# On-chip spreading of the lookup ids by TensorE in place of per-table broadcast DMAs, with the bottom feature moved to the last slot

A Trainium2 kernel in raw Bass, reviewed for correctness before it was run.

## The reference

~~~python
import numpy as np
import jax
import jax.numpy as jnp
def _softmax(x, axis=-1):
    return jax.nn.softmax(x, axis=axis)
def _gelu(x):
    return jax.nn.gelu(x, approximate=True)
def _silu(x):
    return jax.nn.silu(x)
def _sigmoid(x):
    return jax.nn.sigmoid(x)
def _layernorm(x, axis=-1, eps=1e-05):
    m = jnp.mean(x, axis=axis, keepdims=True)
    v = jnp.var(x, axis=axis, keepdims=True)
    return (x - m) / jnp.sqrt(v + eps)
def _scatter_add(tgt, idx, src, axis=0):
    return tgt.at[idx].add(src)
def _segment_sum(src, seg, n):
    return jax.ops.segment_sum(src, seg, n)
kernel_name = 'mk_dlrm_tower_d1_rec_r8_547c8e'
def setup_inputs(seed: int=0):
    np.random.seed(seed)
    _w = jnp.asarray
    def _rec_inputs():
        import jax
        import jax.numpy as jnp
        _tk = jax.random.key(seed)
        ids = jnp.stack([jax.random.randint(jax.random.fold_in(_tk, 200 + f), (512,), 0, v, jnp.int32) for f, v in enumerate([125000, 1000, 1000, 12500, 1000, 12500, 12500, 12500, 1250, 12500, 12500, 12500, 1250, 1250, 12500, 1250, 1000, 1000, 1000, 1250, 1000, 1000, 1250, 1250, 1000, 1000])], axis=1)
        tbl_0 = 0.05 * jax.random.normal(jax.random.fold_in(_tk, 500 + 0), (125000, 128), jnp.float32)
        tbl_1 = 0.05 * jax.random.normal(jax.random.fold_in(_tk, 500 + 1), (1000, 128), jnp.float32)
        tbl_2 = 0.05 * jax.random.normal(jax.random.fold_in(_tk, 500 + 2), (1000, 128), jnp.float32)
        tbl_3 = 0.05 * jax.random.normal(jax.random.fold_in(_tk, 500 + 3), (12500, 128), jnp.float32)
        tbl_4 = 0.05 * jax.random.normal(jax.random.fold_in(_tk, 500 + 4), (1000, 128), jnp.float32)
        tbl_5 = 0.05 * jax.random.normal(jax.random.fold_in(_tk, 500 + 5), (12500, 128), jnp.float32)
        tbl_6 = 0.05 * jax.random.normal(jax.random.fold_in(_tk, 500 + 6), (12500, 128), jnp.float32)
        tbl_7 = 0.05 * jax.random.normal(jax.random.fold_in(_tk, 500 + 7), (12500, 128), jnp.float32)
        tbl_8 = 0.05 * jax.random.normal(jax.random.fold_in(_tk, 500 + 8), (1250, 128), jnp.float32)
        tbl_9 = 0.05 * jax.random.normal(jax.random.fold_in(_tk, 500 + 9), (12500, 128), jnp.float32)
        tbl_10 = 0.05 * jax.random.normal(jax.random.fold_in(_tk, 500 + 10), (12500, 128), jnp.float32)
        tbl_11 = 0.05 * jax.random.normal(jax.random.fold_in(_tk, 500 + 11), (12500, 128), jnp.float32)
        tbl_12 = 0.05 * jax.random.normal(jax.random.fold_in(_tk, 500 + 12), (1250, 128), jnp.float32)
        tbl_13 = 0.05 * jax.random.normal(jax.random.fold_in(_tk, 500 + 13), (1250, 128), jnp.float32)
        tbl_14 = 0.05 * jax.random.normal(jax.random.fold_in(_tk, 500 + 14), (12500, 128), jnp.float32)
        tbl_15 = 0.05 * jax.random.normal(jax.random.fold_in(_tk, 500 + 15), (1250, 128), jnp.float32)
        tbl_16 = 0.05 * jax.random.normal(jax.random.fold_in(_tk, 500 + 16), (1000, 128), jnp.float32)
        tbl_17 = 0.05 * jax.random.normal(jax.random.fold_in(_tk, 500 + 17), (1000, 128), jnp.float32)
        tbl_18 = 0.05 * jax.random.normal(jax.random.fold_in(_tk, 500 + 18), (1000, 128), jnp.float32)
        tbl_19 = 0.05 * jax.random.normal(jax.random.fold_in(_tk, 500 + 19), (1250, 128), jnp.float32)
        tbl_20 = 0.05 * jax.random.normal(jax.random.fold_in(_tk, 500 + 20), (1000, 128), jnp.float32)
        tbl_21 = 0.05 * jax.random.normal(jax.random.fold_in(_tk, 500 + 21), (1000, 128), jnp.float32)
        tbl_22 = 0.05 * jax.random.normal(jax.random.fold_in(_tk, 500 + 22), (1250, 128), jnp.float32)
        tbl_23 = 0.05 * jax.random.normal(jax.random.fold_in(_tk, 500 + 23), (1250, 128), jnp.float32)
        tbl_24 = 0.05 * jax.random.normal(jax.random.fold_in(_tk, 500 + 24), (1000, 128), jnp.float32)
        tbl_25 = 0.05 * jax.random.normal(jax.random.fold_in(_tk, 500 + 25), (1000, 128), jnp.float32)
        _rk = jax.random.fold_in(_tk, 7)
        r_bottom_output = -0.000520686 + 1.00062 * jax.random.normal(jax.random.fold_in(_rk, 101), (512, 128), jnp.float32)
        W_top1 = 0.0456912 * jax.random.normal(jax.random.fold_in(_tk, 801), (479, 512), jnp.float32)
        W_top2 = 0.0441942 * jax.random.normal(jax.random.fold_in(_tk, 802), (512, 256), jnp.float32)
        W_top3 = 0.0625 * jax.random.normal(jax.random.fold_in(_tk, 803), (256, 1), jnp.float32)
        b_top1 = jnp.zeros((512,), jnp.float32)
        b_top2 = jnp.zeros((256,), jnp.float32)
        return (r_bottom_output, ids, tbl_0, tbl_1, tbl_2, tbl_3, tbl_4, tbl_5, tbl_6, tbl_7, tbl_8, tbl_9, tbl_10, tbl_11, tbl_12, tbl_13, tbl_14, tbl_15, tbl_16, tbl_17, tbl_18, tbl_19, tbl_20, tbl_21, tbl_22, tbl_23, tbl_24, tbl_25, W_top1, b_top1, W_top2, b_top2, W_top3)
    r_bottom_output, ids, tbl_0, tbl_1, tbl_2, tbl_3, tbl_4, tbl_5, tbl_6, tbl_7, tbl_8, tbl_9, tbl_10, tbl_11, tbl_12, tbl_13, tbl_14, tbl_15, tbl_16, tbl_17, tbl_18, tbl_19, tbl_20, tbl_21, tbl_22, tbl_23, tbl_24, tbl_25, W_top1, b_top1, W_top2, b_top2, W_top3 = _rec_inputs()
    def _L0_rec_setup():
        import jax, jax.numpy as jnp
        import numpy as np
        NUM_FEATURES = 27
        _TRIU_I, _TRIU_J = np.triu_indices(NUM_FEATURES, k=1)
        key = jax.random.key(seed)
        k1, k2 = jax.random.split(key)
        bottom_output = jax.random.normal(k1, (2048, 128), dtype=jnp.float32)
        embeddings = jax.random.normal(k2, (2048, 26, 128), dtype=jnp.float32)
        return {'bottom_output': bottom_output, 'embeddings': embeddings}
    _L0_rec_all = _L0_rec_setup()
    _L0_rec_in = {k: v for k, v in _L0_rec_all.items() if k in ()}
    del _L0_rec_all
    return {'r_bottom_output': r_bottom_output, 'ids': ids, 'tbl_0': tbl_0, 'tbl_1': tbl_1, 'tbl_2': tbl_2, 'tbl_3': tbl_3, 'tbl_4': tbl_4, 'tbl_5': tbl_5, 'tbl_6': tbl_6, 'tbl_7': tbl_7, 'tbl_8': tbl_8, 'tbl_9': tbl_9, 'tbl_10': tbl_10, 'tbl_11': tbl_11, 'tbl_12': tbl_12, 'tbl_13': tbl_13, 'tbl_14': tbl_14, 'tbl_15': tbl_15, 'tbl_16': tbl_16, 'tbl_17': tbl_17, 'tbl_18': tbl_18, 'tbl_19': tbl_19, 'tbl_20': tbl_20, 'tbl_21': tbl_21, 'tbl_22': tbl_22, 'tbl_23': tbl_23, 'tbl_24': tbl_24, 'tbl_25': tbl_25, 'W_top1': W_top1, 'b_top1': b_top1, 'W_top2': W_top2, 'b_top2': b_top2, 'W_top3': W_top3}
def reference(r_bottom_output, ids, tbl_0, tbl_1, tbl_2, tbl_3, tbl_4, tbl_5, tbl_6, tbl_7, tbl_8, tbl_9, tbl_10, tbl_11, tbl_12, tbl_13, tbl_14, tbl_15, tbl_16, tbl_17, tbl_18, tbl_19, tbl_20, tbl_21, tbl_22, tbl_23, tbl_24, tbl_25, W_top1, b_top1, W_top2, b_top2, W_top3):
    import jax
    import jax.numpy as jnp
    def _L0_rec_ref(bottom_output, embeddings):
        import jax, jax.numpy as jnp
        import numpy as np
        NUM_FEATURES = 27
        _TRIU_I, _TRIU_J = np.triu_indices(NUM_FEATURES, k=1)
        all_emb = jnp.concatenate([bottom_output[:, None, :], embeddings], axis=1)
        gram = jnp.einsum('bfd,bgd->bfg', all_emb, all_emb)
        return gram[:, _TRIU_I, _TRIU_J]
    e = jnp.stack([tbl_0[ids[:, 0]], tbl_1[ids[:, 1]], tbl_2[ids[:, 2]], tbl_3[ids[:, 3]], tbl_4[ids[:, 4]], tbl_5[ids[:, 5]], tbl_6[ids[:, 6]], tbl_7[ids[:, 7]], tbl_8[ids[:, 8]], tbl_9[ids[:, 9]], tbl_10[ids[:, 10]], tbl_11[ids[:, 11]], tbl_12[ids[:, 12]], tbl_13[ids[:, 13]], tbl_14[ids[:, 14]], tbl_15[ids[:, 15]], tbl_16[ids[:, 16]], tbl_17[ids[:, 17]], tbl_18[ids[:, 18]], tbl_19[ids[:, 19]], tbl_20[ids[:, 20]], tbl_21[ids[:, 21]], tbl_22[ids[:, 22]], tbl_23[ids[:, 23]], tbl_24[ids[:, 24]], tbl_25[ids[:, 25]]], axis=1)
    z = _L0_rec_ref(r_bottom_output, e)
    z = z.reshape(z.shape[0], -1)
    h = jnp.concatenate([z, r_bottom_output], axis=1)
    h = jnp.maximum(h @ W_top1 + b_top1, 0.0)
    h = jnp.maximum(h @ W_top2 + b_top2, 0.0)
    y = h @ W_top3
    return y
_drawn_inputs = setup_inputs
def setup_inputs(seed=0):
    import zlib
    import numpy as np
    out = dict(_drawn_inputs(seed))
    spreads = {'b_top1': (0.0, 0.1), 'b_top2': (0.0, 0.1)}
    factors = {}
    for name, (base, spread) in spreads.items():
        noise = np.random.default_rng([zlib.crc32(name.encode()), seed]).standard_normal(out[name].shape)
        drawn = base * np.exp(spread * noise) if base else spread * noise
        out[name] = jnp.asarray(drawn.astype(out[name].dtype))
    for name, factor in factors.items():
        out[name] = (out[name] * factor).astype(out[name].dtype)
    return out
~~~

## The kernel before

This version passed the check below.

~~~python
from contextlib import ExitStack
import concourse.bass as bass
from concourse import mybir
F32 = mybir.dt.float32
F32R = mybir.dt.float32r
I32 = mybir.dt.int32
ALU = mybir.AluOpType
ACT = mybir.ActivationFunctionType
B = 512
D = 128
TABLES = 26
NF = TABLES + 1
LANES = 128
TILES = B // LANES
Q = 4
QP = 32
FP = 28
U = LANES // Q
LOOKED_UP = [1, 2, 4, 8, 16, 17, 12, 18, 20, 13, 21, 24, 15, 25]
LONG = [8, 12, 13, 15]
NL = len(LOOKED_UP)
GATHERED = [i for i in range(TABLES) if i not in LOOKED_UP]
NG = len(GATHERED)
SLOTS = [0] + [i + 1 for i in GATHERED + LOOKED_UP]
GROUP = 4
GROUPS = [range(a, min(a + GROUP, NG + 1)) for a in range(1, NG + 1, GROUP)]
TURNS = len(GROUPS)
KP = 125
KCS = (8, 10)
MAX_KC = max(KCS)
MAX_HALF = MAX_KC // 2
SPREAD = 112
DELTAS = NF // 2
ZG = 9
ZC = NF // ZG
ZK = ZG * DELTAS
H1, H2 = 512, 256
M1, M2 = H1 // 128, H2 // 128
UNIT = 16
UNITS = U // UNIT
STEPS = 4
STEP = U // STEPS
BANKS = 2
GPS = 3
TOP = 3
LOOK = 4
WARM_UP = 3
WARM_ON = 4
OH_RING = 4
HL_RING = 2
RAW_RING = 3
ID_RING = 4
FAR_RING = 3
def slot_of(j):
    return 1 + NG + j
def chunks(j):
    return KCS[1] if LOOKED_UP[j] in LONG else KCS[0]
def by_act(j):
    return j == 0 or LOOKED_UP[j] in LONG
def act_made(j):
    return sum(by_act(i) for i in range(j + 1))
def row_column(j, c):
    return (KCS[0] if LOOKED_UP[j] in LONG else 0) + c
def work_order():
    order = []
    behind = {1: (0, 0), 3: (0, 1), 4: (0, 2), 6: (1, 0), 7: (1, 1), 9: (1, 2), 10: (2, 0), 12: (2, 1), 13: (2, 2)}
    order += [("compare", 0, 0)]
    for j in range(NL):
        if j + 1 < NL:
            order.append(("compare", j + 1, 0))
        order.append(("look", j, 0))
        if j in behind:
            order.append(("turn", *behind[j]))
    order += [("bottom", 0, 0), ("bottom", 0, 1),
              ("gram", 0, 0), ("turn", 3, 0), ("gram", 0, 1), ("bottom", 1, 0), ("gram", 0, 2), ("turn", 3, 1), ("gram", 0, 3),
              ("gram", 1, 0), ("turn", 3, 2), ("gram", 1, 1), ("pairs", 0, 0), ("gram", 1, 2),
              ("l1", 0, 0), ("l1", 0, 1), ("gram", 1, 3), ("l1", 0, 2), ("l1", 0, 3), ("bottom", 1, 1),
              ("gram", 2, 0), ("l2", 0, 0), ("gram", 2, 1), ("l2", 0, 1), ("pairs", 1, 0), ("bottom", 2, 0),
              ("gram", 2, 2), ("l1", 1, 0), ("l1", 1, 1), ("gram", 2, 3), ("l1", 1, 2), ("l1", 1, 3), ("bottom", 2, 1),
              ("gram", 3, 0), ("l2", 1, 0), ("gram", 3, 1), ("pairs", 2, 0), ("l2", 1, 1), ("l3", 0, 0),
              ("gram", 3, 2), ("l1", 2, 0), ("l1", 2, 1), ("gram", 3, 3), ("l1", 2, 2), ("l1", 2, 3),
              ("bottom", 3, 0), ("bottom", 3, 1), ("l3", 1, 0), ("l2", 2, 0), ("l2", 2, 1), ("pairs", 3, 0),
              ("l3", 2, 0), ("l1", 3, 0), ("l1", 3, 1), ("l1", 3, 2), ("l1", 3, 3), ("l2", 3, 0), ("l2", 3, 1),
              ("l3", 3, 0)]
    return order
ORDER = work_order()
USES = [s for s in ORDER if s[0] in ("turn", "pairs", "l2", "l3")]
def bank(step, i, part=0):
    return USES.index((step, i, part)) % BANKS
def gram_bank(t, unit):
    return (UNITS * t + unit) % GPS
def top_bank(n):
    return GPS + n % TOP
def paired(j):
    return j % 2 == 1
def turn_count(t, g):
    return TURNS * t + g + 1
def tower(nc, bottom, ids, ids_t, tables, w1, b1, w2, b2, w3, out):
    ctx = ExitStack()
    with ctx:
        def sb(name, shape, dt=F32):
            return ctx.enter_context(nc.sbuf_tensor(name, shape, dt))
        def sem(name):
            return ctx.enter_context(nc.semaphore(name))
        with (nc.sbuf_tensor("far", [KP, FAR_RING, B], F32) as far,
              nc.sbuf_tensor("away", [KP, B], F32) as away,
              nc.sbuf_tensor("first_i", [1, B], I32) as first_i,
              nc.sbuf_tensor("ones", [1, 128], F32R) as ones):
            pass
        gram = sb("gram", [128, 2, NF, U])
        pairs = sb("pairs", [128, NF - 1 + DELTAS, QP])
        first_f = sb("first_f", [1, B], F32R)
        ids_sb = sb("ids_sb", [128, TILES * TABLES], I32)
        bot = sb("bot", [128, B])
        rows = sb("rows", [128, TILES, NG, D])
        emb = sb("emb", [128, TILES, LANES, FP])
        z = sb("z", [128, NF * DELTAS])
        zt = sb("zt", [ZK, 2, ZC, LANES])
        h1 = sb("h1", [128, 2, M1, LANES])
        h2 = sb("h2", [128, 2, M2, LANES])
        y = sb("y", [1, B])
        raw = sb("raw", [KP, RAW_RING, MAX_KC * D])
        hi = sb("hi", [KP, HL_RING, MAX_KC * D], F32R)
        lo = sb("lo", [KP, HL_RING, MAX_KC * D], F32R)
        ids_b = sb("ids_b", [128, ID_RING, B], I32)
        onehot = sb("onehot", [KP, OH_RING, MAX_HALF, B], F32R)
        row_i = sb("row_i", [KP, sum(KCS)], I32)
        row_f = sb("row_f", [KP, sum(KCS)])
        scrap = sb("scrap", [KP, 1])
        neg_row = sb("neg_row", [KP, sum(KCS)])
        ident = sb("ident", [128, 128])
        w1z = sb("w1z", [ZK, ZC, H1])
        w1b = sb("w1b", [128, H1])
        w2_sb = sb("w2_sb", [128, M1, H2])
        w3_sb = sb("w3_sb", [128, M2])
        b1_sb = sb("b1_sb", [128, M1])
        b2_sb = sb("b2_sb", [128, M2])
        ring = ctx.enter_context(nc.psum_tensor("ring", [128, BANKS, 512], F32))
        acc = ctx.enter_context(nc.psum_tensor("acc", [128, GPS + TOP, 512], F32))
        ids_in = sem("ids_in")
        bot_in = sem("bot_in")
        w_in = sem("w_in")
        first_raw_in = sem("first_raw_in")
        raw_in = [sem(f"raw_in{k}") for k in range(RAW_RING)]
        idb_in = [sem(f"idb_in{k}") for k in range(ID_RING)]
        rows_in = [[sem(f"rows_in{t}_{g}") for g in range(TURNS)] for t in range(TILES)]
        out_done = sem("out_done")
        ident_set = sem("ident_set")
        ones_set = sem("ones_set")
        row_set = sem("row_set")
        row_ready = sem("row_ready")
        hi_ready = sem("hi_ready")
        lo_ready = sem("lo_ready")
        first_in = sem("first_in")
        first_ready = sem("first_ready")
        ids_spread = sem("ids_spread")
        far_ready = sem("far_ready")
        away_ready = sem("away_ready")
        oh_dve = sem("oh_dve")
        oh_act = sem("oh_act")
        oh_used = sem("oh_used")
        turned = sem("turned")
        emb_look = sem("emb_look")
        emb_bot = sem("emb_bot")
        emb_turned = sem("emb_turned")
        gram_done = sem("gram_done")
        cut_act = sem("cut_act")
        cut_dve = sem("cut_dve")
        pairs_ready = sem("pairs_ready")
        z_ready = sem("z_ready")
        pairs_done = sem("pairs_done")
        zt_ready = sem("zt_ready")
        l1_done = sem("l1_done")
        h1_ready = sem("h1_ready")
        l2_done = sem("l2_done")
        h2_act = sem("h2_act")
        h2_dve = sem("h2_dve")
        l3_done = sem("l3_done")
        y_ready = sem("y_ready")
        block = ctx.enter_context(nc.Block())
        @block.sync
        def _(sp):
            def load_ids(j):
                if j >= ID_RING:
                    if j == ID_RING:
                        sp.wait_ge(oh_dve, 2)
                    else:
                        sp.wait_ge(far_ready, j - ID_RING)
                sp.dma_start(ids_b[:, j % ID_RING, :],
                             ids_t[j:j + 1, :].broadcast_to([128, B])).then_inc(idb_in[j % ID_RING], 16)
            def load_rows(j, c0, c1, landed):
                table = tables[LOOKED_UP[j]].rearrange("(p k) d -> p (k d)", k=chunks(j))
                for p0, p1 in ((0, SPREAD), (SPREAD, KP)):
                    sp.dma_start(raw[p0:p1, j % RAW_RING, c0 * D:c1 * D],
                                 table[p0:p1, c0 * D:c1 * D]).then_inc(landed, 16)
            sp.dma_start(first_i[:], ids_t[0:1, :]).then_inc(first_in, 16)
            load_rows(0, 0, chunks(0) // 2, first_raw_in)
            load_ids(0)
            load_rows(0, chunks(0) // 2, chunks(0), raw_in[0])
            for j in range(1, NL):
                load_ids(j)
                if j >= RAW_RING:
                    sp.wait_ge(lo_ready, 2 * (j - RAW_RING + 1))
                load_rows(j, 0, chunks(j), raw_in[j % RAW_RING])
                if j == NL // 2 - 2:
                    sp.dma_start(bot[:], bottom).then_inc(bot_in, 16)
            sp.dma_start(w1z[:], w1[0:ZC * ZK, :].rearrange("(c k) n -> k c n", c=ZC)).then_inc(w_in, 16)
            sp.dma_start(w1b[:], w1[ZC * ZK:, :]).then_inc(w_in, 16)
            sp.dma_start(w2_sb[:], w2.rearrange("(c k) n -> k c n", c=M1)).then_inc(w_in, 16)
            sp.dma_start(w3_sb[:], w3).then_inc(w_in, 16)
            sp.dma_start(b1_sb[:], b1).then_inc(w_in, 16)
            sp.dma_start(b2_sb[:], b2).then_inc(w_in, 16)
            for t in range(TILES):
                sp.wait_ge(y_ready, t + 1)
                sp.dma_start(out[t * LANES:(t + 1) * LANES, :].rearrange("b o -> o b"),
                             y[:, t * LANES:(t + 1) * LANES]).then_inc(out_done, 16)
            sp.wait_ge(out_done, 16 * TILES)
        @block.gpsimd
        def _(pool):
            for a, n in ((0, KCS[0]), (KCS[0], KCS[1])):
                nc.gpsimd.iota(row_i[:, a:a + n], pattern=[[1, n]], base=0, channel_multiplier=n).then_inc(row_set, 1)
            pool.wait_ge(ones_set, 1)
            nc.gpsimd.affine_select(out=ident[:], in_=ident[:], compare_op=ALU.is_equal, fill=0.0, base=0,
                                    pattern=[[-1, 128]], channel_multiplier=1).then_inc(ident_set, 1)
            pool.wait_ge(ids_in, 16)
            for t in range(TILES):
                for g, slots in enumerate(GROUPS):
                    for slot in slots:
                        table = GATHERED[slot - 1]
                        col = t * TABLES + table
                        nc.gpsimd.indirect_dma_start(
                            out=rows[:, t, slot - 1, :], out_offset=None, in_=tables[table],
                            in_offset=bass.IndirectOffsetOnAxis(ap=ids_sb[:, col:col + 1], axis=0),
                        ).then_inc(rows_in[t][g], 16)
        @block.scalar
        def _(act):
            def split(j, half=0):
                if j >= HL_RING:
                    act.wait_ge(oh_used, 2 * (j - HL_RING + 1))
                if j == 0:
                    each = chunks(0) // 2 * D
                    act.wait_ge(raw_in[0] if half else first_raw_in, 32)
                    part = slice(half * each, (half + 1) * each)
                    nc.scalar.copy(hi[:, 0, part], raw[:, 0, part]).then_inc(hi_ready, 1)
                    return
                act.wait_ge(raw_in[j % RAW_RING], 32 * (j // RAW_RING + 1))
                nc.scalar.copy(hi[:, j % HL_RING, 0:chunks(j) * D], raw[:, j % RAW_RING, 0:chunks(j) * D]
                               ).then_inc(hi_ready, 2)
            def difference(j):
                act.wait_ge(idb_in[j % ID_RING], 16 * (j // ID_RING + 1))
                if j > FAR_RING:
                    act.wait_ge(oh_dve, 2 * (j - FAR_RING + 1))
                c = row_column(j, 0)
                nc.scalar.activation(far[:, j % FAR_RING, :], ids_b[0:KP, j % ID_RING, :], ACT.Identity,
                                     bias=neg_row[:, c:c + 1]).then_inc(far_ready, 1)
            act.dma_start(ids_sb[:], ids).then_inc(ids_in, 16)
            act.wait_ge(row_ready, 2)
            nc.scalar.activation(scrap[:], neg_row[:, 0:1], ACT.Abs)
            for step, t, part in ORDER:
                if step == "compare":
                    if t == 0:
                        split(0, 0)
                        act.wait_ge(ids_spread, 2)
                    elif t < HL_RING:
                        split(t)
                    if by_act(t):
                        if t:
                            act.wait_ge(oh_act, act_made(t - 1))
                        c = row_column(t, 0)
                        if t:
                            act.wait_ge(far_ready, t)
                            nc.scalar.activation(away[:], far[:, t % FAR_RING, :], ACT.Abs).then_inc(away_ready, 1)
                        else:
                            nc.scalar.activation(away[:], acc[0:KP, LOOK + 1, :], ACT.Abs, bias=neg_row[:, c:c + 1]
                                                 ).then_inc(away_ready, 1)
                        act.wait_ge(away_ready, act_made(t))
                        n = 2 * t
                        if n >= OH_RING:
                            act.wait_ge(oh_used, n - OH_RING + 1)
                        nc.scalar.activation(onehot[:, n % OH_RING, 0, :], away[:], ACT.Relu,
                                             bias=1.0, scale=-1.0).then_inc(oh_act, 1)
                    if t == 0:
                        split(0, 1)
                    if t + 1 < NL:
                        difference(t + 1)
                elif step == "look":
                    if t + HL_RING < NL:
                        split(t + HL_RING)
                    first, n = (t - 1, 2) if paired(t) else (t, 1)
                    if paired(t) or t == NL - 1:
                        act.wait_ge(oh_used, 2 * (t + 1))
                        b = first % LOOK
                        nc.scalar.copy(emb[:, :, :, slot_of(first):slot_of(first) + n],
                                       acc[:, b:b + n, :].rearrange("d j (t p) -> d t p j", t=TILES)
                                       ).then_inc(emb_look, n)
                    if t == NL // 2:
                        act.wait_ge(bot_in, 16)
                        nc.scalar.copy(emb[:, :, :, 0].rearrange("d t (u q) -> d t q u", q=Q),
                                       bot[:].rearrange("d (t q u) -> d t q u", t=TILES, q=Q)).then_inc(emb_bot, 1)
                elif step == "turn":
                    act.wait_ge(turned, turn_count(t, part))
                    b = bank(step, t, part)
                    slots = GROUPS[part]
                    n = len(slots)
                    nc.scalar.copy(emb[:, t, :, slots[0]:slots[0] + n],
                                   ring[:, b, 0:n * LANES].rearrange("d (p f) -> d p f", f=n)
                                   ).then_inc(emb_turned, 1)
                elif step == "gram":
                    if part != STEPS // UNITS - 1:
                        continue
                    if t >= 2:
                        act.wait_ge(pairs_ready, 2 * (t - 1))
                    act.wait_ge(gram_done, t * UNITS + 1)
                    nc.scalar.copy(gram[:, t % 2, :, 0:UNIT].rearrange("p g u -> p u g"),
                                   acc[:, gram_bank(t, 0), 0:UNIT * NF].rearrange("p (u g) -> p u g", g=NF)
                                   ).then_inc(cut_act, 1)
                elif step == "pairs":
                    if t >= 2:
                        act.wait_ge(l1_done, 2 * (t - 1))
                    act.wait_ge(pairs_done, t + 1)
                    b = bank(step, t)
                    nc.scalar.copy(zt[:, t % 2, :, :], ring[0:ZK, b, 0:ZC * LANES].rearrange("k (c p) -> k c p", c=ZC)
                                   ).then_inc(zt_ready, 1)
                elif step == "l1":
                    if t == 0:
                        act.wait_ge(w_in, 16 * 6)
                    if t >= 2:
                        act.wait_ge(l2_done, M2 * (t - 1))
                    half, m = divmod(part, M1 // 2)
                    if m == 0:
                        continue
                    act.wait_ge(l1_done, 2 * t + half + 1)
                    for n in range(M1 // 2):
                        m = M1 // 2 * half + n
                        nc.scalar.activation(h1[:, t % 2, m, :], acc[:, top_bank(2 * t + half), n * LANES:(n + 1) * LANES],
                                             ACT.Relu, bias=b1_sb[:, m:m + 1]).then_inc(h1_ready, 1)
                elif step == "l2":
                    if t >= 2:
                        act.wait_ge(l3_done, t - 1)
                    if t == TILES - 1 and part == 1:
                        continue
                    b = bank(step, t, part)
                    act.wait_ge(l2_done, M2 * t + part + 1)
                    nc.scalar.activation(h2[:, t % 2, part, :], ring[:, b, 0:LANES], ACT.Relu,
                                         bias=b2_sb[:, part:part + 1]).then_inc(h2_act, 1)
                elif step == "l3":
                    b = bank(step, t)
                    act.wait_ge(l3_done, t + 1)
                    nc.scalar.copy(y[0:1, t * LANES:(t + 1) * LANES], ring[0:1, b, 0:LANES]).then_inc(y_ready, 1)
        @block.vector
        def _(dve):
            nc.vector.memset(ident[:], 1.0).then_inc(ones_set, 1)
            nc.vector.memset(ones[:].bitcast(F32), 1.0).then_inc(first_ready, 1)
            dve.wait_ge(row_set, 2)
            nc.vector.tensor_copy(row_f[:], row_i[:]).then_inc(row_ready, 1)
            nc.vector.tensor_scalar(neg_row[:], row_i[:], -1.0, None, ALU.mult).then_inc(row_ready, 1)
            dve.wait_ge(first_in, 16)
            nc.vector.tensor_copy(first_f[:], first_i[:]).then_inc(first_ready, 1)
            dve.wait_ge(row_ready, 2)
            def rest(t, start, end, halves):
                dve.wait_ge(hi_ready, 2 if end == chunks(t) * D and t == 0 else 2 * t + halves)
                if t >= HL_RING:
                    dve.wait_ge(oh_used, 2 * (t - HL_RING + 1))
                nc.vector.tensor_tensor(lo[:, t % HL_RING, start:end], raw[:, t % RAW_RING, start:end],
                                        hi[:, t % HL_RING, start:end].bitcast(F32),
                                        ALU.subtract).then_inc(lo_ready, halves)
            for step, t, part in ORDER:
                if step == "compare":
                    if t == 0:
                        dve.wait_ge(ids_spread, 1)
                    else:
                        dve.wait_ge(far_ready, t)
                    for half in range(2):
                        n = 2 * t + half
                        if n >= OH_RING:
                            dve.wait_ge(oh_used, n - OH_RING + 1)
                        if n == 1:
                            dve.wait_ge(idb_in[0], 16)
                        of = far[:, t % FAR_RING, :] if t else ids_b[0:KP, 0, :] if half else acc[0:KP, LOOK, :]
                        for k in range(1 if by_act(t) and half == 0 else 0, chunks(t) // 2):
                            c = half * chunks(t) // 2 + k
                            number = float(c) if t else row_f[:, row_column(0, c):row_column(0, c) + 1]
                            ins = nc.vector.tensor_scalar(onehot[:, n % OH_RING, k, :], of, number, None, ALU.is_equal)
                        ins.then_inc(oh_dve, 1)
                        if t == 0:
                            rest(0, half * chunks(0) // 2 * D, (half + 1) * chunks(0) // 2 * D, 1)
                        elif half == 0:
                            rest(t, 0, chunks(t) * D, 2)
                elif step == "gram":
                    if part != STEPS - 1:
                        continue
                    if t >= 2:
                        dve.wait_ge(pairs_ready, 2 * (t - 1))
                    dve.wait_ge(gram_done, t * UNITS + 2)
                    nc.vector.tensor_copy(gram[:, t % 2, :, UNIT:2 * UNIT].rearrange("p g u -> p u g"),
                                          acc[:, gram_bank(t, 1), 0:UNIT * NF].rearrange("p (u g) -> p u g", g=NF)
                                          ).then_inc(cut_dve, 1)
                    dve.wait_ge(cut_dve, t + 1)
                    dve.wait_ge(cut_act, t + 1)
                    if t:
                        dve.wait_ge(z_ready, t)
                    nc.vector.transpose(pairs[:, 0:NF - 1, :], gram[:, t % 2, 1:NF, :]).then_inc(pairs_ready, 1)
                    nc.vector.transpose(pairs[:, NF - 1:, :], gram[:, t % 2, 0:DELTAS, :]).then_inc(pairs_ready, 1)
                    dve.wait_ge(pairs_ready, 2 * (t + 1))
                    if t:
                        dve.wait_ge(pairs_done, t)
                    start = pairs[:, 0, 0:1]
                    picked = bass.AP(start.tensor, start.offset, [list(start.ap[0]), [QP + 1, NF], [QP, DELTAS]])
                    nc.vector.tensor_copy(z[:].rearrange("p (g e) -> p g e", g=NF), picked).then_inc(z_ready, 1)
                elif step == "l2" and (t, part) == (TILES - 1, 1):
                    dve.wait_ge(w_in, 16 * 6)
                    dve.wait_ge(l3_done, t - 1)
                    b = bank(step, t, 1)
                    dve.wait_ge(l2_done, M2 * t + 2)
                    nc.vector.tensor_scalar(h2[:, t % 2, 1, :], ring[:, b, 0:LANES],
                                            b2_sb[:, 1:2], 0.0, ALU.add, ALU.max).then_inc(h2_dve, 1)
        @block.tensor
        def _(pe):
            def wait_emptied(step, t, part=0):
                n = USES.index((step, t, part))
                if n < BANKS:
                    return
                was, i, g = USES[n - BANKS]
                if was == "turn":
                    pe.wait_ge(emb_turned, turn_count(i, g))
                elif was == "pairs":
                    pe.wait_ge(zt_ready, i + 1)
                elif was == "l2":
                    pe.wait_ge(h2_act, M2 * i + g + 1)
                elif was == "l3":
                    pe.wait_ge(y_ready, i + 1)
            def warm(count):
                for n in range(count):
                    nc.tensor.matmul(acc[:, 0, 0:LANES], ident[:], ident[:], start=True, stop=True)
            pe.wait_ge(ident_set, 1)
            warm(WARM_UP)
            for step, t, part in ORDER:
                b = bank(step, t, part) if step in ("turn", "pairs", "l2", "l3") else None
                if step == "compare":
                    if t > 0:
                        continue
                    pe.wait_ge(first_ready, 2)
                    for n in range(2):
                        nc.tensor.matmul(acc[:, LOOK + n, :], ones[:], first_f[:], start=True, stop=True
                                         ).then_inc(ids_spread, 1)
                    warm(WARM_ON)
                elif step == "look":
                    if t >= LOOK:
                        pe.wait_ge(emb_look, (t - LOOK) // 2 * 2 + 2)
                    for half in range(2):
                        n = 2 * t + half
                        pe.wait_ge(oh_dve, n + 1)
                        pe.wait_ge(hi_ready, n + 1)
                        for part_of in (hi, lo):
                            if part_of is lo:
                                pe.wait_ge(lo_ready, n + 1)
                            each = chunks(t) // 2
                            for i in range(each):
                                k = (i + 1) % each if half == 0 and by_act(t) else i
                                c = each * half + k
                                if part_of is hi and c == 0 and by_act(t):
                                    pe.wait_ge(oh_act, act_made(t))
                                mm = nc.tensor.matmul(acc[:, t % LOOK, :], part_of[:, t % HL_RING, c * D:(c + 1) * D],
                                                      onehot[:, n % OH_RING, k, :],
                                                      start=(half == 0 and i == 0 and part_of is hi),
                                                      stop=(half == 1 and i == each - 1 and part_of is lo))
                        mm.then_inc(oh_used, 1)
                elif step == "turn":
                    wait_emptied(step, t, part)
                    slots = GROUPS[part]
                    pe.wait_ge(rows_in[t][part], 16 * len(slots))
                    turn = ring[:, b, 0:len(slots) * LANES].rearrange("d (p f) -> d p f", f=len(slots))
                    for n, slot in enumerate(slots):
                        mm = nc.tensor.transpose(turn[:, :, n], rows[:, t, slot - 1, :],
                                                 ident[:])
                    mm.then_inc(turned, 1)
                elif step == "gram":
                    unit, rest = divmod(part, STEPS // UNITS)
                    if part == 0:
                        if t == 0:
                            pe.wait_ge(emb_bot, 1)
                            pe.wait_ge(emb_look, NL)
                        pe.wait_ge(emb_turned, turn_count(t, TURNS - 1))
                    n = UNITS * t + unit
                    if n >= GPS and rest == 0:
                        i, half = divmod(n - GPS, UNITS)
                        pe.wait_ge(cut_dve if half else cut_act, i + 1)
                    for k in range(rest * STEP, (rest + 1) * STEP):
                        for q in range(Q):
                            one = emb[:, t, Q * (UNIT * unit + k) + q, 0:NF]
                            mm = nc.tensor.matmul(acc[QP * q:QP * q + NF, gram_bank(t, unit), k * NF:(k + 1) * NF],
                                                  one, one, start=True, stop=True)
                    if rest == STEPS // UNITS - 1:
                        mm.then_inc(gram_done, 1)
                elif step == "pairs":
                    wait_emptied(step, t)
                    pe.wait_ge(z_ready, t + 1)
                    for c in range(ZC):
                        mm = nc.tensor.transpose(ring[0:ZK, b, c * LANES:(c + 1) * LANES],
                                                 z[:, c * ZK:(c + 1) * ZK], ident[:])
                    mm.then_inc(pairs_done, 1)
                elif step == "bottom":
                    if t == 0 and part == 0:
                        pe.wait_ge(w_in, 16 * 6)
                        pe.wait_ge(emb_look, NL // LOOK * LOOK)
                    n = 2 * t + part
                    if n >= TOP:
                        pe.wait_ge(h1_ready, M1 // 2 * (n - TOP + 1))
                    for m in range(M1 // 2):
                        c = M1 // 2 * part + m
                        nc.tensor.matmul(acc[:, top_bank(n), m * LANES:(m + 1) * LANES], w1b[:, c * 128:(c + 1) * 128],
                                         bot[:, t * LANES:(t + 1) * LANES], start=(m == 0), stop=False)
                elif step == "l1":
                    half, m = divmod(part, M1 // 2)
                    if part == 0:
                        pe.wait_ge(zt_ready, t + 1)
                    for c in range(ZC):
                        mm = nc.tensor.matmul(acc[:, top_bank(2 * t + half), m * LANES:(m + 1) * LANES],
                                              w1z[:, c, part * 128:(part + 1) * 128], zt[:, t % 2, c, :],
                                              start=False, stop=(m == M1 // 2 - 1 and c == ZC - 1))
                    if part % 2:
                        mm.then_inc(l1_done, 1)
                elif step == "l2":
                    wait_emptied(step, t, part)
                    for k in range(M1):
                        if part == 0:
                            pe.wait_ge(h1_ready, M1 * t + k + 1)
                        mm = nc.tensor.matmul(ring[:, b, 0:LANES], w2_sb[:, k, part * 128:(part + 1) * 128],
                                              h1[:, t % 2, k, :], start=(k == 0), stop=(k == M1 - 1))
                    mm.then_inc(l2_done, 1)
                elif step == "l3":
                    wait_emptied(step, t)
                    for k in range(M2):
                        if t == TILES - 1 and k == 1:
                            pe.wait_ge(h2_dve, 1)
                        else:
                            pe.wait_ge(h2_act, M2 * t + k + 1)
                        mm = nc.tensor.matmul(ring[0:1, b, 0:LANES], w3_sb[:, k:k + 1], h2[:, t % 2, k, :],
                                              start=(k == 0), stop=(k == M2 - 1))
                    mm.then_inc(l3_done, 1)
def pair_rows():
    rows = []
    for g in range(NF):
        for delta in range(1, DELTAS + 1):
            i, j = sorted((SLOTS[g], SLOTS[(g + delta) % NF]))
            rows.append(i * (2 * NF - i - 1) // 2 + j - i - 1)
    return rows
def kernel(**inputs):
    import numpy as np
    import concourse.bacc as bacc
    from concourse.bass_utils import run_bass_kernel_spmd
    nc = bacc.Bacc("TRN2", target_bir_lowering=False, num_devices=1)
    arrays = {}
    def given(name, array):
        array = np.ascontiguousarray(array)
        arrays[name] = array
        return nc.dram_tensor(name, array.shape, mybir.dt.from_np(array.dtype), kind="ExternalInput").ap()
    w1 = np.asarray(inputs["W_top1"])
    order = pair_rows() + list(range(NF * DELTAS, w1.shape[0]))
    ids = np.asarray(inputs["ids"]).reshape(TILES, Q, U, TABLES).transpose(0, 2, 1, 3).reshape(TILES, LANES, TABLES)
    bottom_d = given("bottom_t", np.asarray(inputs["r_bottom_output"]).T)
    ids_d = given("ids", ids.transpose(1, 0, 2).reshape(LANES, TILES * TABLES))
    ids_t_d = given("ids_t", ids.reshape(B, TABLES).T[LOOKED_UP])
    tables_d = [given(f"tbl_{i}", inputs[f"tbl_{i}"]) for i in range(TABLES)]
    w1_d = given("w1", w1[order])
    b1_d = given("b1", np.asarray(inputs["b_top1"]).reshape(M1, 128).T)
    w2_d = given("w2", inputs["W_top2"])
    b2_d = given("b2", np.asarray(inputs["b_top2"]).reshape(M2, 128).T)
    w3_d = given("w3", np.asarray(inputs["W_top3"]).reshape(M2, 128).T)
    out_d = nc.dram_tensor("out", (B, 1), F32, kind="ExternalOutput").ap()
    tower(nc, bottom_d, ids_d, ids_t_d, tables_d, w1_d, b1_d, w2_d, b2_d, w3_d, out_d)
    return run_bass_kernel_spmd(nc, [arrays], core_ids=[0]).results[0]["out"]
~~~

## The change

The version before loads the ids of each looked-up table with a DMA that repeats one row over 128 partitions. This version loads all 14 id rows once into `idt_i`, converts them to `idt`, and lets TensorE spread row j over the partitions, from j = 1 on with a one-column selector from `pick`, into PSUM banks that no lookup is using at that time. ScalarE then subtracts the row number straight from PSUM into the `far` ring, for table 0 as well. The feature order is also shifted so that gathered tables take slots 0 to 11, looked-up tables 12 to 25 and the bottom output slot 26.

~~~diff
--- before.py
+++ after.py
@@ -20,11 +20,11 @@
 LONG = [8, 12, 13, 15]
 NL = len(LOOKED_UP)
 GATHERED = [i for i in range(TABLES) if i not in LOOKED_UP]
 NG = len(GATHERED)
-SLOTS = [0] + [i + 1 for i in GATHERED + LOOKED_UP]
+SLOTS = [i + 1 for i in GATHERED + LOOKED_UP] + [0]
 GROUP = 4
-GROUPS = [range(a, min(a + GROUP, NG + 1)) for a in range(1, NG + 1, GROUP)]
+GROUPS = [range(a, min(a + GROUP, NG)) for a in range(0, NG, GROUP)]
 TURNS = len(GROUPS)
 KP = 125
 KCS = (8, 10)
 MAX_KC = max(KCS)
@@ -48,14 +48,15 @@
 WARM_ON = 4
 OH_RING = 4
 HL_RING = 2
 RAW_RING = 3
-ID_RING = 4
 FAR_RING = 3
 def slot_of(j):
-    return 1 + NG + j
+    return NG + j
 def chunks(j):
     return KCS[1] if LOOKED_UP[j] in LONG else KCS[0]
+def spread_bank(j):
+    return LOOK - 1 if j == 1 else LOOK + (j + 1) % 2
 def by_act(j):
     return j == 0 or LOOKED_UP[j] in LONG
 def act_made(j):
     return sum(by_act(i) for i in range(j + 1))
@@ -103,14 +104,14 @@
         def sem(name):
             return ctx.enter_context(nc.semaphore(name))
         with (nc.sbuf_tensor("far", [KP, FAR_RING, B], F32) as far,
               nc.sbuf_tensor("away", [KP, B], F32) as away,
-              nc.sbuf_tensor("first_i", [1, B], I32) as first_i,
+              nc.sbuf_tensor("idt_i", [NL, B], I32) as idt_i, nc.sbuf_tensor("idt", [NL, B], F32R) as idt,
+              nc.sbuf_tensor("pick", [NL, NL], F32R) as pick,
               nc.sbuf_tensor("ones", [1, 128], F32R) as ones):
             pass
         gram = sb("gram", [128, 2, NF, U])
         pairs = sb("pairs", [128, NF - 1 + DELTAS, QP])
-        first_f = sb("first_f", [1, B], F32R)
         ids_sb = sb("ids_sb", [128, TILES * TABLES], I32)
         bot = sb("bot", [128, B])
         rows = sb("rows", [128, TILES, NG, D])
         emb = sb("emb", [128, TILES, LANES, FP])
@@ -121,9 +122,8 @@
         y = sb("y", [1, B])
         raw = sb("raw", [KP, RAW_RING, MAX_KC * D])
         hi = sb("hi", [KP, HL_RING, MAX_KC * D], F32R)
         lo = sb("lo", [KP, HL_RING, MAX_KC * D], F32R)
-        ids_b = sb("ids_b", [128, ID_RING, B], I32)
         onehot = sb("onehot", [KP, OH_RING, MAX_HALF, B], F32R)
         row_i = sb("row_i", [KP, sum(KCS)], I32)
         row_f = sb("row_f", [KP, sum(KCS)])
         scrap = sb("scrap", [KP, 1])
@@ -141,19 +141,19 @@
         bot_in = sem("bot_in")
         w_in = sem("w_in")
         first_raw_in = sem("first_raw_in")
         raw_in = [sem(f"raw_in{k}") for k in range(RAW_RING)]
-        idb_in = [sem(f"idb_in{k}") for k in range(ID_RING)]
         rows_in = [[sem(f"rows_in{t}_{g}") for g in range(TURNS)] for t in range(TILES)]
         out_done = sem("out_done")
         ident_set = sem("ident_set")
         ones_set = sem("ones_set")
         row_set = sem("row_set")
         row_ready = sem("row_ready")
         hi_ready = sem("hi_ready")
         lo_ready = sem("lo_ready")
-        first_in = sem("first_in")
+        idt_in = sem("idt_in")
         first_ready = sem("first_ready")
+        pick_ready = sem("pick_ready")
         ids_spread = sem("ids_spread")
         far_ready = sem("far_ready")
         away_ready = sem("away_ready")
         oh_dve = sem("oh_dve")
@@ -179,27 +179,17 @@
         y_ready = sem("y_ready")
         block = ctx.enter_context(nc.Block())
         @block.sync
         def _(sp):
-            def load_ids(j):
-                if j >= ID_RING:
-                    if j == ID_RING:
-                        sp.wait_ge(oh_dve, 2)
-                    else:
-                        sp.wait_ge(far_ready, j - ID_RING)
-                sp.dma_start(ids_b[:, j % ID_RING, :],
-                             ids_t[j:j + 1, :].broadcast_to([128, B])).then_inc(idb_in[j % ID_RING], 16)
             def load_rows(j, c0, c1, landed):
                 table = tables[LOOKED_UP[j]].rearrange("(p k) d -> p (k d)", k=chunks(j))
                 for p0, p1 in ((0, SPREAD), (SPREAD, KP)):
                     sp.dma_start(raw[p0:p1, j % RAW_RING, c0 * D:c1 * D],
                                  table[p0:p1, c0 * D:c1 * D]).then_inc(landed, 16)
-            sp.dma_start(first_i[:], ids_t[0:1, :]).then_inc(first_in, 16)
+            sp.dma_start(idt_i[:], ids_t).then_inc(idt_in, 16)
             load_rows(0, 0, chunks(0) // 2, first_raw_in)
-            load_ids(0)
             load_rows(0, chunks(0) // 2, chunks(0), raw_in[0])
             for j in range(1, NL):
-                load_ids(j)
                 if j >= RAW_RING:
                     sp.wait_ge(lo_ready, 2 * (j - RAW_RING + 1))
                 load_rows(j, 0, chunks(j), raw_in[j % RAW_RING])
                 if j == NL // 2 - 2:
@@ -225,12 +215,12 @@
             pool.wait_ge(ids_in, 16)
             for t in range(TILES):
                 for g, slots in enumerate(GROUPS):
                     for slot in slots:
-                        table = GATHERED[slot - 1]
+                        table = GATHERED[slot]
                         col = t * TABLES + table
                         nc.gpsimd.indirect_dma_start(
-                            out=rows[:, t, slot - 1, :], out_offset=None, in_=tables[table],
+                            out=rows[:, t, slot, :], out_offset=None, in_=tables[table],
                             in_offset=bass.IndirectOffsetOnAxis(ap=ids_sb[:, col:col + 1], axis=0),
                         ).then_inc(rows_in[t][g], 16)
         @block.scalar
         def _(act):
@@ -246,13 +236,13 @@
                 act.wait_ge(raw_in[j % RAW_RING], 32 * (j // RAW_RING + 1))
                 nc.scalar.copy(hi[:, j % HL_RING, 0:chunks(j) * D], raw[:, j % RAW_RING, 0:chunks(j) * D]
                                ).then_inc(hi_ready, 2)
             def difference(j):
-                act.wait_ge(idb_in[j % ID_RING], 16 * (j // ID_RING + 1))
-                if j > FAR_RING:
+                act.wait_ge(ids_spread, j + 2)
+                if j >= FAR_RING:
                     act.wait_ge(oh_dve, 2 * (j - FAR_RING + 1))
                 c = row_column(j, 0)
-                nc.scalar.activation(far[:, j % FAR_RING, :], ids_b[0:KP, j % ID_RING, :], ACT.Identity,
+                nc.scalar.activation(far[:, j % FAR_RING, :], acc[0:KP, spread_bank(j), :], ACT.Identity,
                                      bias=neg_row[:, c:c + 1]).then_inc(far_ready, 1)
             act.dma_start(ids_sb[:], ids).then_inc(ids_in, 16)
             act.wait_ge(row_ready, 2)
             nc.scalar.activation(scrap[:], neg_row[:, 0:1], ACT.Abs)
@@ -267,20 +257,21 @@
                         if t:
                             act.wait_ge(oh_act, act_made(t - 1))
                         c = row_column(t, 0)
                         if t:
-                            act.wait_ge(far_ready, t)
+                            act.wait_ge(far_ready, t + 1)
                             nc.scalar.activation(away[:], far[:, t % FAR_RING, :], ACT.Abs).then_inc(away_ready, 1)
                         else:
-                            nc.scalar.activation(away[:], acc[0:KP, LOOK + 1, :], ACT.Abs, bias=neg_row[:, c:c + 1]
+                            nc.scalar.activation(away[:], acc[0:KP, spread_bank(0), :], ACT.Abs, bias=neg_row[:, c:c + 1]
                                                  ).then_inc(away_ready, 1)
                         act.wait_ge(away_ready, act_made(t))
                         n = 2 * t
                         if n >= OH_RING:
                             act.wait_ge(oh_used, n - OH_RING + 1)
                         nc.scalar.activation(onehot[:, n % OH_RING, 0, :], away[:], ACT.Relu,
                                              bias=1.0, scale=-1.0).then_inc(oh_act, 1)
                     if t == 0:
+                        difference(0)
                         split(0, 1)
                     if t + 1 < NL:
                         difference(t + 1)
                 elif step == "look":
@@ -294,9 +285,9 @@
                                        acc[:, b:b + n, :].rearrange("d j (t p) -> d t p j", t=TILES)
                                        ).then_inc(emb_look, n)
                     if t == NL // 2:
                         act.wait_ge(bot_in, 16)
-                        nc.scalar.copy(emb[:, :, :, 0].rearrange("d t (u q) -> d t q u", q=Q),
+                        nc.scalar.copy(emb[:, :, :, NF - 1].rearrange("d t (u q) -> d t q u", q=Q),
                                        bot[:].rearrange("d (t q u) -> d t q u", t=TILES, q=Q)).then_inc(emb_bot, 1)
                 elif step == "turn":
                     act.wait_ge(turned, turn_count(t, part))
                     b = bank(step, t, part)
@@ -353,10 +344,12 @@
             nc.vector.memset(ones[:].bitcast(F32), 1.0).then_inc(first_ready, 1)
             dve.wait_ge(row_set, 2)
             nc.vector.tensor_copy(row_f[:], row_i[:]).then_inc(row_ready, 1)
             nc.vector.tensor_scalar(neg_row[:], row_i[:], -1.0, None, ALU.mult).then_inc(row_ready, 1)
-            dve.wait_ge(first_in, 16)
-            nc.vector.tensor_copy(first_f[:], first_i[:]).then_inc(first_ready, 1)
+            dve.wait_ge(idt_in, 16)
+            nc.vector.tensor_copy(idt[:], idt_i[:]).then_inc(first_ready, 1)
+            dve.wait_ge(ident_set, 1)
+            nc.vector.tensor_copy(pick[:], ident[0:NL, 0:NL]).then_inc(pick_ready, 1)
             dve.wait_ge(row_ready, 2)
             def rest(t, start, end, halves):
                 dve.wait_ge(hi_ready, 2 if end == chunks(t) * D and t == 0 else 2 * t + halves)
                 if t >= HL_RING:
@@ -368,19 +361,19 @@
                 if step == "compare":
                     if t == 0:
                         dve.wait_ge(ids_spread, 1)
                     else:
-                        dve.wait_ge(far_ready, t)
+                        dve.wait_ge(far_ready, t + 1)
                     for half in range(2):
                         n = 2 * t + half
                         if n >= OH_RING:
                             dve.wait_ge(oh_used, n - OH_RING + 1)
                         if n == 1:
-                            dve.wait_ge(idb_in[0], 16)
-                        of = far[:, t % FAR_RING, :] if t else ids_b[0:KP, 0, :] if half else acc[0:KP, LOOK, :]
+                            dve.wait_ge(far_ready, 1)
+                        of = far[:, t % FAR_RING, :] if n else acc[0:KP, LOOK, :]
                         for k in range(1 if by_act(t) and half == 0 else 0, chunks(t) // 2):
                             c = half * chunks(t) // 2 + k
-                            number = float(c) if t else row_f[:, row_column(0, c):row_column(0, c) + 1]
+                            number = float(c) if n else row_f[:, row_column(0, c):row_column(0, c) + 1]
                             ins = nc.vector.tensor_scalar(onehot[:, n % OH_RING, k, :], of, number, None, ALU.is_equal)
                         ins.then_inc(oh_dve, 1)
                         if t == 0:
                             rest(0, half * chunks(0) // 2 * D, (half + 1) * chunks(0) // 2 * D, 1)
@@ -431,21 +424,33 @@
                     pe.wait_ge(y_ready, i + 1)
             def warm(count):
                 for n in range(count):
                     nc.tensor.matmul(acc[:, 0, 0:LANES], ident[:], ident[:], start=True, stop=True)
+            def spread(j):
+                nc.tensor.matmul(acc[:, spread_bank(j), :], pick[:, j:j + 1].broadcast_to([NL, 128]), idt[:],
+                                 start=True, stop=True).then_inc(ids_spread, 1)
             pe.wait_ge(ident_set, 1)
             warm(WARM_UP)
             for step, t, part in ORDER:
                 b = bank(step, t, part) if step in ("turn", "pairs", "l2", "l3") else None
                 if step == "compare":
-                    if t > 0:
-                        continue
-                    pe.wait_ge(first_ready, 2)
-                    for n in range(2):
-                        nc.tensor.matmul(acc[:, LOOK + n, :], ones[:], first_f[:], start=True, stop=True
-                                         ).then_inc(ids_spread, 1)
-                    warm(WARM_ON)
+                    if t == 0:
+                        pe.wait_ge(first_ready, 2)
+                        for bank_of in (LOOK, spread_bank(0)):
+                            nc.tensor.matmul(acc[:, bank_of, :], ones[:], idt[0:1, :], start=True, stop=True
+                                             ).then_inc(ids_spread, 1)
+                        pe.wait_ge(pick_ready, 1)
+                        spread(1)
+                        warm(WARM_ON)
+                    elif t + 1 < NL:
+                        if t == 1:
+                            pe.wait_ge(oh_dve, 1)
+                        else:
+                            pe.wait_ge(far_ready, t - 1 if t > 2 else 1)
+                        spread(t + 1)
                 elif step == "look":
+                    if t == spread_bank(1):
+                        pe.wait_ge(far_ready, 2)
                     if t >= LOOK:
                         pe.wait_ge(emb_look, (t - LOOK) // 2 * 2 + 2)
                     for half in range(2):
                         n = 2 * t + half
@@ -470,9 +475,9 @@
                     slots = GROUPS[part]
                     pe.wait_ge(rows_in[t][part], 16 * len(slots))
                     turn = ring[:, b, 0:len(slots) * LANES].rearrange("d (p f) -> d p f", f=len(slots))
                     for n, slot in enumerate(slots):
-                        mm = nc.tensor.transpose(turn[:, :, n], rows[:, t, slot - 1, :],
+                        mm = nc.tensor.transpose(turn[:, :, n], rows[:, t, slot, :],
                                                  ident[:])
                     mm.then_inc(turned, 1)
                 elif step == "gram":
                     unit, rest = divmod(part, STEPS // UNITS)
~~~

## The check

The check is the build for the chip, then a run in the instruction-level simulator with its race detector on. The run must end, and the outputs must be finite and agree with the reference within bounds. The ways it can end:

A. it passes
B. a data race: two accesses to the same memory (SBUF, PSUM or DRAM) that nothing orders, a PSUM bank conflict among them
C. a semaphore race: a wait that different increments can meet, or an increment or clear that is not ordered with a wait and can change what the wait sees
D. deadlock or hang: instructions wait on each other for ever, whether the build finds the cycle, the simulator stops, or the run times out
E. NaN or inf turns up in an output or on the way
F. wrong values: finite, but they differ from the reference by more than the check allows
G. a read of memory that was never written or still holds another tile's data, or an access out of bounds
H. the build refuses the kernel: no space, an operand or instruction that the hardware rules do not allow, or a check of the builder such as low-precision accumulation
I. the chip stops the program with an error

## The review, before the run

**SBUF scope reuse, the riskiest part.** The `with (...): pass` block frees its tensors at once, so the tensors that follow lie on the same bytes. This is safe only while the scope stays under `gram` and `pairs`, which are first written after the lookups.
- Bytes per partition before: `far` 6144 + `away` 2048 + `first_i` 2048 + `ones` 512 = 10752.
- Cover: `gram` 2·27·32·4 = 6912, plus `pairs` 39·32·4 = 4992, ends at 11904. The old scope fitted, and `first_f` was kept outside it.
- Now: `far` 0–6144, `away` to 8192, `idt_i` to 10240, `idt` to 12288, `pick` to about 12344, `ones` to about 12860. This passes 11904.
- With `first_f` gone, `ids_sb` takes 11904–12320 and `bot` takes 12320–14368.

So `ids_sb` lies on `idt` columns 416–511 and on the start of `pick`, in partitions 0–13. `bot` lies on the end of `pick` and on `ones`.

`act.dma_start(ids_sb[:], ids)` signals only `ids_in`, and only Pool waits on that. The DVE copy into `idt` waits on `idt_in` and `row_set`; the copy into `pick` adds `ident_set`, which Pool raises before its own wait on `ids_in`. Nothing orders the DMA against either DVE write. The gathers also read `ids_sb` while DVE writes float ids over it. `bot` is loaded at j = 5 while PE still reads `pick` for later spreads.

**PSUM spread banks.** `spread_bank` gives 5 for j = 0, 3 for j = 1, 5 for even j ≥ 2 and 4 for odd j ≥ 3.
- At PE compare t = 1, `spread(2)` writes bank 5 after `pe.wait_ge(oh_dve, 1)`. That wait shows only that DVE finished with bank 4 (`acc[0:KP, LOOK, :]`). Bank 5 is read by ScalarE for `away` and in `difference(0)`. ScalarE first waits for a table DMA in `split(0, 0)`, so it may read late. No wait on `far_ready >= 1` protects it.
- For t > 2, `spread(t + 1)` reuses the bank read by `difference(t - 1)`, whose increment makes `far_ready` equal t. The wait is `t - 1`. At t = 3, `spread(4)` needs 3 and waits for 2.
- The look before compare t is look t − 2. Through `oh_dve` it proves only `far_ready >= t - 1`, and through `hi_ready` only that `difference(t - 2)` is past. Neither closes the gap.

The Trainium skill's PSUM page says that a TensorE write and a ScalarE read of one bank and quadrant must be ordered by software, since the chip does not arbitrate.

**Checked and found safe.**
- `ids_spread`: two increments for table 0, then one per j, so `j + 2` is right in `difference(j)`.
- DVE and `away` waits of `far_ready >= t + 1` match the new count that includes `difference(0)`.
- `far` ring: `difference(j)` from j = 3 waits for `oh_dve >= 2*(j - 2)`, both halves of table j − 3.
- Bank 3: `spread(1)` is read by `difference(1)`, and look 3 waits for `far_ready >= 2`.
- Top banks: look 13 needs every difference, so the later `bottom` writes are ordered.
- Deadlock: each spread is issued before the difference that needs it, and PE waits only on earlier work. No cycle found.
- Slots: groups 0–3, 4–7 and 8–11, lookups 12–25, bottom 26 inside `FP` = 28. `pair_rows` follows `SLOTS`, so W1 is permuted consistently.
- Numerics: ids are below 1250, and the 0/1 selector sums one nonzero term.
- The zero-step stationary operand `pick[...].broadcast_to` is a small build risk.

**Least trusted place:** the grown scope over `ids_sb` and `bot`, then the waits before `spread(t + 1)`. Corrupt gather indices or wrong values would follow, but the race detector should see the unordered accesses first.

A 2%, B 87%, C 1%, D 1%, E 1%, F 2%, G 3%, H 2%, I 1%.

Forecast: B

## The result

The version failed with a data race.

~~~text
RaceCondition: Single-core race (core 0)
WRITE(idt) without proper synchronization with prior op WRITE(ids_sb) that updates ids_in to 16, but this WRITE only waited on ids_in >= 0. The prior op is SDMA packets on HWDGE queue of Activation (qActDynamicHW) engines 0,1,2,3,4,5,6,7,8,9,10,11,12,13,14,15 (#0 on engine 0).
Prior Instruction I-263 : ACT DMACopy out=[dt.int32@ids_sb_set:[[104, 128], [1, 104]]] in=[dt.int32@ids_set:[[104, 128], [1, 104]]] queue=qActDynamicHW mode=Copy oob_is_err=True cce_op=AluOpType.bypass single_packet=False ant_dge_precooked=True  update:S[ids_in]+=16
Current Instruction I-505 : DVE TensorCopy wait:S[idt_in]>=16 out=[dt.float32r@idt_set:[[512, 14], [1, 512]]] in=[dt.int32@idt_i_set:[[512, 14], [1, 512]]]  update:S[first_ready]++1
~~~

## The repair

A later version passed the same check. Against the failing version:

~~~diff
--- before.py
+++ after.py
@@ -111,15 +111,15 @@
             pass
         gram = sb("gram", [128, 2, NF, U])
         pairs = sb("pairs", [128, NF - 1 + DELTAS, QP])
+        zt = sb("zt", [ZK, 2, ZC, LANES])
+        h1 = sb("h1", [128, 2, M1, LANES])
+        h2 = sb("h2", [128, 2, M2, LANES])
+        z = sb("z", [128, NF * DELTAS])
+        y = sb("y", [1, B])
         ids_sb = sb("ids_sb", [128, TILES * TABLES], I32)
         bot = sb("bot", [128, B])
         rows = sb("rows", [128, TILES, NG, D])
         emb = sb("emb", [128, TILES, LANES, FP])
-        z = sb("z", [128, NF * DELTAS])
-        zt = sb("zt", [ZK, 2, ZC, LANES])
-        h1 = sb("h1", [128, 2, M1, LANES])
-        h2 = sb("h2", [128, 2, M2, LANES])
-        y = sb("y", [1, B])
         raw = sb("raw", [KP, RAW_RING, MAX_KC * D])
         hi = sb("hi", [KP, HL_RING, MAX_KC * D], F32R)
         lo = sb("lo", [KP, HL_RING, MAX_KC * D], F32R)
@@ -442,10 +442,10 @@
                         spread(1)
                         warm(WARM_ON)
                     elif t + 1 < NL:
-                        if t == 1:
+                        if t == 2:
                             pe.wait_ge(oh_dve, 1)
                         else:
-                            pe.wait_ge(far_ready, t - 1 if t > 2 else 1)
+                            pe.wait_ge(far_ready, t)
                         spread(t + 1)
                 elif step == "look":
                     if t == spread_bank(1):
~~~

## Which parts matter

Each of these was run through the same check:

- only the part of the repair at lines 114 to 114 (from `ids_sb = sb("ids_sb", [128, TILES * TABLES], I32)`) of the failing version: was refused by the build ("ValueError: Tensor name 'z' already used (TensorDebugInfo(tensor_name='z', format='NC', shape=VecI64([128, 351]))) /   line 581, in kernel: tower(nc, bottom_d, ids_d, ids_t_d, tables_d, w1_d, b1_d, w2_d, b2_d, w3_d, out_d) /   line 123, in tower: z = sb("z", [128, NF * DELTAS])")
- only the part of the repair at lines 445 to 448 (from `if t == 1:`) of the failing version: failed with a data race, as before
- the repair without its part at lines 118 to 122 (from `z = sb("z", [128, NF * DELTAS])`) of the failing version: was refused by the build ("ValueError: Tensor name 'z' already used (TensorDebugInfo(tensor_name='z', format='NC', shape=VecI64([128, 351]))) /   line 581, in kernel: tower(nc, bottom_d, ids_d, ids_t_d, tables_d, w1_d, b1_d, w2_d, b2_d, w3_d, out_d) /   line 123, in tower: z = sb("z", [128, NF * DELTAS])")
- the repair without its part at lines 445 to 448 (from `if t == 1:`) of the failing version: failed with a data race ("PsumBankConflict: PSUM bank conflict (core 0): PE WRITE(acc) and the earlier Activation READ(acc) both use PSUM bank 7, partitions 0-31, and nothing orders them: the earlier instruction is Activation instruction #6 and engine PE is only synchronized with Activation instructions through #0. Two engines may not access one 2048-byte PSUM bank within the same 32-partition quadrant at the same time, reads included and whether or not their bytes overlap (here partitions 0-124 on Activation and 0-127 on PE): the bank is one single-ported RAM per partition and t")

## Why

**Where the bytes overlap.** The `with (...): pass` scope frees its tensors at once, so the tensors declared after it take the same SBUF bytes. That is harmless only where the two are never live at once and something orders their accesses. `gram` and `pairs` are such tensors, being first written after the early ones are finished.

Per partition, `gram` takes 2·27·32·4 = 6912 bytes and `pairs` takes 39·32·4 = 4992, so the cover ends at 11904. The old scope (`far` 6144, `away` 2048, `first_i` 2048, `ones` 512) ended at 10752 and fitted. The change adds `idt` and `pick`:

- `idt_i` ends at 10240
- `idt` ends at 12288
- `pick` ends at about 12344
- `ones` ends at about 12856

Removing `first_f` puts `ids_sb` directly after `pairs`, at 11904–12320. In partitions 0–13 it therefore shares bytes with `idt` columns 416–511 and the first eight columns of `pick`.

**How the message comes about.** `act.dma_start(ids_sb[:], ids).then_inc(ids_in, 16)` is waited on only by Pool. The DVE line `nc.vector.tensor_copy(idt[:], idt_i[:])` follows waits on `row_set` and `idt_in`. Pool raises `row_set` before its own `pool.wait_ge(ids_in, 16)`. DVE thus knows nothing of `ids_in`, which is the tool's "only waited on ids_in >= 0".

A wait that merely orders the two writes would not repair this. As the code stands, Pool needs `ids_sb` for its gathers while PE still needs `idt` for later spreads, so either order of the two writes alone can destroy live data. By the code, holding the `idt` copy back until every gather had landed would keep these two apart, but it would stall the lookups behind the gathers; that was not run.

**The second fault.** In the failing version PE reaches `spread(2)` at compare 1 after waiting only on `ident_set`, `first_ready`, `pick_ready` and `oh_dve`. None of these comes from ScalarE.

`spread(2)` writes `acc` index 5. ScalarE reads that bank for `away` of table 0 and again in `difference(0)`. `oh_dve >= 1` covers only DVE's read of index 4. With `ring` in PSUM banks 0–1, `acc` index 5 is bank 7.

The run of the repair without its wait part stops at exactly that bank, with PE synchronised with ScalarE "only" through instruction #0. That fits `spread(2)`: by `spread(4)`, the next write to index 5, PE has waited on `hi_ready` in look 0 and look 1.

**The repair.**
- Moving `zt`, `h1`, `h2`, `z` and `y` ahead of `ids_sb` puts 3072 bytes of `zt` at 11904–14976. The whole scope now lies under `gram`, `pairs` and `zt`. `zt` is first written after `pairs_done`, behind every spread in PE's order. This removes the overlap itself.
- `pe.wait_ge(far_ready, t)` makes `spread(t + 1)` wait for `difference(t - 1)`, the last reader of its bank. At t = 1 that is `difference(0)`, which also follows the `away` read. At t = 2 the bank is index 4, last read by DVE, so `oh_dve >= 1` is the matching wait. This is a true ordering.

**What the runs decide.** The wait part alone fails with a data race, as before. The move alone gets past that race and fails with the bank conflict. Both are needed.

The two builds refused for the name `z` show only that the additions and deletions form one move. Of the moved tensors, `zt` alone covers the excess by arithmetic; moving it alone was not run. At t = 2 the old wait was not a hole, since look 0 had already waited on `oh_dve`.

**What is not settled.** No message shows the overlaps of `bot` with `pick` and `ones`, or of `ids_sb` with `pick`. The short wait for t > 2 has no message of its own either. Which of the two ScalarE reads is "#6" is not shown.

## On a chip

Yes, by the code: `ids_sb` and `idt` are live at once in the same bytes, so either gather indices become float bits or lookup ids become raw integers. The Trainium skill's PSUM page says that a TensorE write beside a ScalarE read of one bank and quadrant is not arbitrated, raises a collision error and returns mostly wrong data, so the second fault could do harm whenever the two overlap in time. Neither was run on a chip.

## The review in hindsight

The review was right, and named the buffers in the tool's message. The deciding step was adding up both sides of the address reuse: the scope "passes 11904", so "`ids_sb` lies on `idt` columns 416–511". It then asked which semaphore DVE holds from the `ids_sb` load, and found that "only Pool waits on that".

It also found the second fault on its own: "That wait shows only that DVE finished with bank 4". The run of the repair without its wait part confirmed this with a conflict on PSUM bank 7, which is `acc` index 5. Its finding that the wait for t > 2 is one short agrees with the repair's `far_ready` count of `t`.

The review speaks mainly of missing order between `ids_sb` and `idt`. It could have said outright that ordering the two writes alone would not do, because as written both tensors are needed over the same span. It does come near this in noting that the gathers read `ids_sb` while DVE writes over it.

## What to carry to other kernels

When tensors are added to a scope whose bytes are handed on, or a tensor after it is removed, sum the bytes on both sides again and name every later tensor that now lies on the scope. For each such pair, ask whether the two are live at the same time; if so, move the tensor, since a wait that only orders the two writes cannot save the data; if not, check that something orders the last access of the one before the first write of the other. When a PSUM bank is given a new writer, list all its last readers by engine and check that the wait counts the reader's own increment or a later one that proves that read done: here a DVE semaphore stood in for a ScalarE read.
